# A change to a kernel

A Trainium2 kernel in Tile. Each change is traced through the code before it is run; then its result is given, and at the end why.

## The inputs

From the reference program:

~~~python
kernel_name = 'mk_macaron_d1_jaxref_r8_cac156'
_drawn_inputs = setup_inputs
def setup_inputs(seed: int=0):
    np.random.seed(seed)
    _w = jnp.asarray
    def _L0_attn_setup():
        import jax, jax.numpy as jnp
        import numpy as np
        B, M, D, H, K, V = (4, 256, 128, 16, 64, 64)
        key = jax.random.key(seed)
        ks = jax.random.split(key, 5)
        return {'x': jax.random.normal(ks[0], (B, M, D), dtype=jnp.float32), 'P_q': jax.random.normal(ks[1], (H, D, K), dtype=jnp.float32) * 0.02, 'P_k': jax.random.normal(ks[2], (H, D, K), dtype=jnp.float32) * 0.02, 'P_v': jax.random.normal(ks[3], (H, D, V), dtype=jnp.float32) * 0.02, 'P_o': jax.random.normal(ks[4], (H, D, V), dtype=jnp.float32) * 0.02}
    _L0_attn_in = _L0_attn_setup()
    def _L0_ffn_setup():
        import jax, jax.numpy as jnp
        import numpy as np
        B, S, H = (2, 256, 128)
        E, F, K = (64, 64, 8)
        G, TG = (8, 4)
        SCALE = 2.5
        F_SH = 64
        def _gate(x, gate_w, gate_bias):
            scores = jax.nn.sigmoid(x @ gate_w.T)
            sc = scores + gate_bias[None, :]
            T = x.shape[0]
            group_scores = jax.lax.top_k(sc.reshape(T, G, E // G), 2)[0].sum(-1)
            _, gidx = jax.lax.top_k(group_scores, TG)
            gmask = jnp.zeros((T, G), sc.dtype).at[jnp.arange(T)[:, None], gidx].set(1.0)
            smask = jnp.repeat(gmask, E // G, axis=1)
            masked = jnp.where(smask > 0, sc, -jnp.inf)
            _, tidx = jax.lax.top_k(masked, K)
            tw = jnp.take_along_axis(scores, tidx, axis=1)
            tw = tw / (tw.sum(-1, keepdims=True) + 1e-20)
            return (tidx, tw * SCALE)
        key = jax.random.key(seed)
        ks = jax.random.split(key, 9)
        def w(k, shape, fan_in):
            return jax.random.normal(k, shape, jnp.float32) / np.float32(np.sqrt(fan_in))
        return {'hidden_states': jax.random.normal(ks[0], (B, S, H), jnp.float32), 'gate_w': w(ks[1], (E, H), H), 'gate_bias': jax.random.normal(ks[2], (E,), jnp.float32) * 0.01, 'We_gate': w(ks[3], (E, H, F), H), 'We_up': w(ks[4], (E, H, F), H), 'We_down': w(ks[5], (E, F, H), F), 'Ws_gate': w(ks[6], (H, F_SH), H), 'Ws_up': w(ks[7], (H, F_SH), H), 'Ws_down': w(ks[8], (F_SH, H), F_SH)}
    _L0_ffn_in = _L0_ffn_setup()
    _d = {'L0_attn_x': _L0_attn_in['x'], 'L0_attn_P_q': _L0_attn_in['P_q'], 'L0_attn_P_k': _L0_attn_in['P_k'], 'L0_attn_P_v': _L0_attn_in['P_v'], 'L0_attn_P_o': _L0_attn_in['P_o'], 'L0_ffn_gate_w': _L0_ffn_in['gate_w'], 'L0_ffn_gate_bias': _L0_ffn_in['gate_bias'], 'L0_ffn_We_gate': _L0_ffn_in['We_gate'], 'L0_ffn_We_up': _L0_ffn_in['We_up'], 'L0_ffn_We_down': _L0_ffn_in['We_down'], 'L0_ffn_Ws_gate': _L0_ffn_in['Ws_gate'], 'L0_ffn_Ws_up': _L0_ffn_in['Ws_up'], 'L0_ffn_Ws_down': _L0_ffn_in['Ws_down']}
    _x0 = _d['L0_attn_x']
    _d['L0_attn_x'] = jax.random.normal(jax.random.fold_in(jax.random.key(seed), 1), (16, 256, 128), dtype=_x0.dtype)
    del _x0
    return _d
def setup_inputs(seed=0):
    import zlib
    import numpy as np
    out = dict(_drawn_inputs(seed))
    spreads = {}
    factors = {'L0_attn_P_q': 6.67, 'L0_attn_P_k': 8.0}
    for name, (base, spread) in spreads.items():
        noise = np.random.default_rng([zlib.crc32(name.encode()), seed]).standard_normal(out[name].shape)
        drawn = base * np.exp(spread * noise) if base else spread * noise
        out[name] = jnp.asarray(drawn.astype(out[name].dtype))
    for name, factor in factors.items():
        out[name] = (out[name] * factor).astype(out[name].dtype)
    return out
~~~

## The kernel

This version passes the check below. Parts that the changes do not touch are left out, as marked.

~~~python
from contextlib import ExitStack
import concourse.bass as bass
import concourse.tile as tile
from concourse import mybir
from concourse.bass import ds
from concourse.bass_types import dram_disjoint_views
from concourse.masks import make_identity
from concourse._compat import with_exitstack
F32 = mybir.dt.float32
F16 = mybir.dt.float16
BF16 = mybir.dt.bfloat16
I32 = mybir.dt.int32
AF = mybir.ActivationFunctionType
ALU = mybir.AluOpType
AX = mybir.AxisListType
ENG = mybir.EngineType
PSUM = bass.MemoryType.PSUM
P = 128
D = 128
B = 16
H = 16
NE = 64
G = 8
EPG = 8
SCALE = 2.5
EPS = 1e-5
NT = 32
CHUNKS = ((4, 12, 16), (16, 12, 4))
SIZES = sorted(CHUNKS[0], reverse=True)
SLOT = tuple(tuple(SIZES.index(n) if SIZES.count(n) == 1 else SIZES.index(n) + c[:i].count(n) for i, n in enumerate(c)) for c in CHUNKS)
START = tuple(tuple(sum(c[:i]) for i in range(len(c))) for c in CHUNKS)
NC = len(SIZES)
CTM = SIZES[0]
WS = 16.0
# ... lines 35 to 40 stand in the diff
def kernel_body(
    ctx: ExitStack,
    tc: tile.TileContext,
    x_in: bass.AP,
    P_q: bass.AP,
    P_k: bass.AP,
    P_v: bass.AP,
    P_o: bass.AP,
    gate_w: bass.AP,
    gate_bias: bass.AP,
    We_gate: bass.AP,
    We_up: bass.AP,
    We_down: bass.AP,
    Ws_gate: bass.AP,
    Ws_up: bass.AP,
    Ws_down: bass.AP,
    out: bass.AP,
):
    nc = tc.nc
    V, S, PE, GP = nc.vector, nc.scalar, nc.tensor, nc.gpsimd
    ctx.enter_context(tc.manual_schedule(engines={ENG.PE, ENG.DVE, ENG.Activation, ENG.Pool, ENG.SP}))
    const = ctx.enter_context(tc.tile_pool(name="const", bufs=1))
    wk = ctx.enter_context(tc.tile_pool(name="wk", bufs=2))
    rt = ctx.enter_context(tc.tile_pool(name="rt", bufs=1))
    ps = ctx.enter_context(tc.tile_pool(name="ps", bufs=2, space=PSUM))
    PSB = {"A": 2, "B": 2, "C": 2, "D": 1, "E": 1}
# ... lines 67 to 80 stand in the diff
        while gens or live:
            if gens and k <= 0 and gens[0][0]():
                live.append(gens.pop(0)[1])
# ... lines 84 to 90 stand in the diff
    xv = x_in.rearrange("b (c p) d -> p (b c) d", p=P)
    ov = out.rearrange("b (c p) d -> p (b c) d", p=P)
    def load_x(a, b):
        nc.sync.dma_start(out=X[:, a:b, :], in_=xv[:, a:b, :])
    load_x(0, CHUNKS[0][0])
    gwf = wk.tile([NE, D], F32, tag="xp", name="gwf", bufs=2)
    nc.sync.dma_start(out=gwf, in_=gate_w)
    idf = const.tile([P, P], F32, name="idf")
    make_identity(nc, idf)
    id16 = const.tile([P, P], F16, name="id16")
    V.tensor_copy(id16, idf)
    neg16 = const.tile([P, P], F16, name="neg16")
    V.tensor_scalar(neg16, idf, -1.0, None, ALU.mult)
    zrow = wk.tile([P, 256], F32, tag="yl", name="zrow", bufs=2)[:, 0:192]
    GP.memset(zrow, 0.0)
    cmask = const.tile([P, 2 * P], F32, name="cmask")
    GP.memset(cmask[:, :P], 0.0)
    GP.affine_select(cmask[:, P:], zrow[:, :P], pattern=[[-1, P]], compare_op=ALU.is_ge, fill=-BIG, base=0, channel_multiplier=1)
    onef = wk.tile([P, P], F32, tag="xn", name="onef", bufs=4)
    GP.memset(onef, 1.0)
    ones16 = const.tile([P, P], F16, name="ones16")
    V.tensor_copy(ones16, onef)
    trf = wk.tile([P, P], F32, tag="xn", name="trf", bufs=4)
    GP.affine_select(trf, onef, pattern=[[1, P]], compare_op=ALU.is_ge, fill=0.0, base=0, channel_multiplier=-1)
    tri16 = const.tile([P, P], F16, name="tri16")
    V.tensor_copy(tri16, trf)
    tnum = const.tile([P, 1], F32, name="tnum")
    GP.iota(tnum, pattern=[[0, 1]], base=0, channel_multiplier=1, allow_small_or_imprecise_dtypes=True)
    biasb = const.tile([P, NE], F32, name="biasb")
    XS = [nc.dram_tensor(f"xslots{c}", ((4 * n + 7) * P, 192), F32, kind="Internal").ap() for c, n in enumerate(SIZES)]
    YS = [nc.dram_tensor(f"yslots{c}", ((4 * n + 7) * P, D), F32, kind="Internal").ap() for c, n in enumerate(SIZES)]
    def clear_slots(c):
        nc.sync.dma_start(out=XS[c].rearrange("(p a) b -> p a b", p=P), in_=zrow.unsqueeze(1).to_broadcast([P, 4 * SIZES[c] + 7, 192]))
    XV = [dram_disjoint_views(XS[c][:, :], SIZES[c] * 4) for c in range(NC)]
    OG, OU, OD = 0, 1024, 2048
    WA = const.tile([P, G, 3072], F16, name="WA")
    WAd = WA[:, :, OD : OD + 1024].rearrange("p g (c t d) -> p g c t d", c=4, t=2)
    def split(dst_h, dst_l, src, scale=WS):
        S.activation(dst_h, src, AF.Copy, scale=scale)
        V.scalar_tensor_tensor(dst_l, src, scale, dst_h, ALU.mult, ALU.subtract)
    gw = const.tile([P, 2, NE], F16, name="gw")
# ... lines 132 to 138 stand in the diff
        nc.sync.dma_start(out=st[64:128, 128:256], in_=Ws_down)
        nc.sync.dma_start(out=biasb, in_=gate_bias.rearrange("(a e) -> a e", a=1).to_broadcast([P, NE]))
        yield
        pt = pst("D", [P, 512])
        PE.transpose(pt[:, :NE], gwf, idf[:NE, :NE])
        split(gw[:, 0, :], gw[:, 1, :], pt[:, :NE])
        yield
# ... lines 146 to 152 stand in the diff
        sts = []
        for k, (load, use) in enumerate(items):
            tag, bufs = stages[k % len(stages)]
            st = wk.tile([P, 512], F32, tag=tag, name="wst", bufs=bufs)
            load(st)
            sts.append((use, st))
            if len(sts) > AHEAD:
                use, st = sts.pop(0)
                use(st)
                yield
        for use, st in sts:
            use(st)
            yield
    def ffn_weights():
        down = We_down.rearrange("(g c t) f d -> t f g c d", g=G, c=4)
        def items(g):
            for o, w in ((OG, We_gate), (OU, We_up)):
                wv = w.rearrange("(g e) d f -> d g e f", g=G)[:, g]
                yield (lambda st, wv=wv: nc.sync.dma_start(out=st.rearrange("p (e f) -> p e f", e=EPG), in_=wv),
                       lambda st, o=o: split(WA[:, g, o : o + 512], WA[:, g, o + 512 : o + 1024], st))
# ... lines 173 to 177 left out
    wq = const.tile([P, 2, 1024], F16, name="wq")
    wkk = const.tile([P, 2, 1024], F16, name="wkk")
    wv_ = const.tile([P, 2, 1024], F16, name="wv_")
    wo = const.tile([P, 2, 8, 128], F16, name="wo")
    def attn_weights():
        def load(st, w, q):
            nc.sync.dma_start(out=st.rearrange("p (h k) -> p h k", h=8), in_=w.rearrange("h d k -> d h k")[:, q * 8 : q * 8 + 8, :])
        todo = [(w, dst, sc, q) for dst, w, sc in ((wq, P_q, WS), (wkk, P_k, WS), (wv_, P_v, 64.0), (wo, P_o, 64.0)) for q in range(2)]
        nxt = None
        for w, dst, sc, q in todo + [(None,) * 4]:
            if w is not None:
                st = wk.tile([P, 512], F32, tag="ob", name="wst", bufs=2)
                load(st, w, q)
            if nxt is not None:
                yield from nxt
            if w is None:
                return
            nxt = attn_split(st, dst, sc, q)
    def attn_split(st, dst, sc, q):
        if dst is wo:
            pt = pst("C", [P, 512])
            for j in range(4):
                PE.transpose(pt[:, j * 128 : j * 128 + 128], st[:, j * 128 : j * 128 + 128], idf)
            split(wo[:, 0, q * 4 : q * 4 + 4, :].rearrange("p a b -> p (a b)"), wo[:, 1, q * 4 : q * 4 + 4, :].rearrange("p a b -> p (a b)"), pt, sc)
        else:
            split(dst[:, 0, q * 512 : q * 512 + 512], dst[:, 1, q * 512 : q * 512 + 512], st, sc)
        yield
    def ln_stats(t0, n, tag, res):
        st = wk.tile([P, n, 6], F32, tag="lb", name="bn", bufs=2)
        mv = wk.tile([P, n, 2], F32, tag=tag + "m", name="mv", bufs=2)
        rs = wk.tile([P, n], F32, tag=tag + "r", name="rs", bufs=2)
# ... lines 209 to 226 stand in the diff
            xn = wk.tile([P, D], F32, tag=tag, name="xn", bufs=bufs)
            V.tensor_scalar(xn, X[:, t, :], mv[:, i, 0:1], rs[:, i : i + 1], ALU.subtract, ALU.mult)
            xns.append(xn)
        yield
        for (t, i, h, l), xn in zip(items, xns):
            S.copy(h, xn)
            GP.tensor_sub(l, xn, h)
    def tokens(t0, a, n, r16, th, tag, exp, scored):
        stats = []
        yield from ln_stats(t0 + a, n, "lf", stats)
        yield from normalize([(t0 + a + i, i, r16[:, a + i, 0:128], r16[:, a + i, 128:256]) for i in range(n)], *stats)
        yield
        yield
        pt = pst(tag, [P, n, 2, 128], F16)
        for i in range(n):
            for k in range(2):
                PE.transpose(pt[:, i, k, :], r16[:, a + i, k * 128 : k * 128 + 128], id16)
        xT = wk.tile([P, n, 2, 128], F16, tag="xTr", name="xTr", bufs=1)
        S.copy(xT, pt)
        yield
        pl = pst(tag, [P, n, NE])
        for i in range(n):
            PE.matmul(pl[:, i, :], xT[:, i, 0, :], gw[:, 0, :], start=True, stop=False)
            PE.matmul(pl[:, i, :], xT[:, i, 1, :], gw[:, 0, :], start=False, stop=False)
            PE.matmul(pl[:, i, :], xT[:, i, 0, :], gw[:, 1, :], start=False, stop=True)
        S.activation(th, pl, AF.Tanh, scale=0.5 / WS)
        scored[0] = a + n
        yield
        pg = pst(tag, [P, n, 128])
        for i in range(n):
            PE.matmul(pg[:, i, :], xT[:, i, 0, :], wsg[:, 0, :], start=True, stop=False)
            PE.matmul(pg[:, i, :], xT[:, i, 1, :], wsg[:, 0, :], start=False, stop=False)
            PE.matmul(pg[:, i, :], xT[:, i, 0, :], wsg[:, 1, :], start=False, stop=True)
        s = wk.tile([P, n, 64], F32, tag="ss", name="ss", bufs=1)
        hm = wk.tile([P, n, 64], F32, tag="sh", name="sh", bufs=1)
        if exp:
            S.activation(s, pg[:, :, 0:64], AF.Tanh, scale=0.5 / WS)
            V.scalar_tensor_tensor(s, s, 1.0, pg[:, :, 0:64], ALU.add, ALU.mult)
            V.scalar_tensor_tensor(hm, s, 0.5 / WS, pg[:, :, 64:128], ALU.mult, ALU.mult)
        else:
            S.activation(s, pg[:, :, 0:64], AF.Silu, scale=1.0 / WS)
            V.tensor_mul(hm, pg[:, :, 64:128], s)
        yield
        ph = pst(tag, [P, 2, 128])
        for j in range(n // 2):
            PE.transpose(ph[:, j, :], hm[:, 2 * j : 2 * j + 2, :].rearrange("p a b -> p (a b)"), idf)
        hh = wk.tile([P, 2, 128], F16, tag="shh", name="shh", bufs=1)
        hl = wk.tile([P, 2, 128], F16, tag="shl", name="shl", bufs=1)
        S.copy(hh[:, : n // 2], ph[:, : n // 2])
        V.tensor_sub(hl[:, : n // 2], ph[:, : n // 2], hh[:, : n // 2])
        yield
        for k in range(2):
            r = slice(64 * k, 64 * k + 64)
            py = pst(tag, [P, n // 2, 128])
            for j in range(n // 2):
                PE.matmul(py[:, j, :], hh[r, j, :], wsd[r, 0, :], start=True, stop=False)
                PE.matmul(py[:, j, :], hl[r, j, :], wsd[r, 0, :], start=False, stop=False)
                PE.matmul(py[:, j, :], hh[r, j, :], wsd[r, 1, :], start=False, stop=True)
            xs = X[:, t0 + a + k : t0 + a + n : 2, :]
            V.scalar_tensor_tensor(xs, py, YSC, xs, ALU.mult, ALU.add)
            yield
    def choose(th, HT, rows, sel):
# ... lines 289 to 352 stand in the diff
        while held.get(xc % 2) not in gone:
            yield
        held[xc % 2] = f, c
# ... lines 356 to 362 stand in the diff
            for a, n in parts:
                while scored[0] < a + n:
# ... lines 365 to 378 stand in the diff
        ci = rt.tile([P, G], I32, tag="r20", name="ci")
        V.tensor_scalar(ci, pc, 127.0, None, ALU.add)
        V.tensor_scalar(ci, ci, 7, None, ALU.logical_shift_right)
        nt = rt.tile([P, G], F32, tag="r23", name="nt")
        V.tensor_copy(nt, ci)
        end = rt.tile([P, G], F32, tag="r22", name="end")
        V.tensor_tensor_scan(end, cmask[:, :G], nt, 0.0, ALU.add, ALU.add)
        first = rt.tile([P, G], F16, tag="r19", name="first")
        V.tensor_sub(first, end, nt)
        yield
        pr = pst(tags[0], [P, CT, G])
        PE.matmul(pr, tri16, sel, start=True, stop=False)
        for t in range(CT - 1):
            PE.matmul(pr[:, t + 1 :, :], ones16, sel[:, t, :].unsqueeze(1).to_broadcast([P, CT - 1 - t, G]), start=False, stop=False)
        PE.matmul(pr, ones16, first.unsqueeze(1).to_broadcast([P, CT, G]), start=False, stop=True)
        sl = rt.tile([P, CT, G], F32, tag="r13", name="sl")
        V.tensor_tensor(sl, pr, sel, ALU.mult)
        yield
        s8 = rt.tile([P, CT, G], F32, tag="r12", name="s8")
        for t in range(CT):
            V.max(s8[:, t, :], sl[:, t, :])
        ix = rt.tile([P, CT, 4], I32, tag="ix", name="ix", bufs=4)
        V.tensor_scalar(ix, s8[:, :, 0:4], -1.0, None, ALU.add)
        moves.append(scatter(rows, ix, XV[xc], CT, (f, c)))
        yield
        cmp = rt.tile([P, G - 1], F32, tag="r8", name="cmp")
        V.tensor_scalar(cmp, end[:, : G - 1], tnum, None, ALU.is_le)
        te = rt.tile([P, 1], F32, tag="r18", name="te")
        V.tensor_reduce(te, cmp, AX.X, ALU.add)
        yield
        pe = pst(tags[0], [1, P])
        PE.transpose(pe, te, idf)
        gid = rt.tile([1, P], I32, tag="gid", name="gid", bufs=3)
        V.tensor_copy(gid, pe)
        res.extend((ix, gid))
        yield
    through = [NT, 0]
    gone, held = {None: True}, {}
    def scatter(rows, ix, xv, CT, key):
        for t in range(CT):
            for k in range(4):
                GP.indirect_dma_start(
                    out=xv[t * 4 + k],
                    out_offset=bass.IndirectOffsetOnAxis(ap=ix[:, t, k : k + 1], axis=0),
                    in_=rows[:, t, :],
                    in_offset=None,
                )
                if t == CT - 1 and k == 3:
                    gone[key] = True
                yield
    def load_ids(gid, t4):
        got = []
        for e in (ENG.PE, ENG.DVE):
            _, v = nc.values_load_multi_w_load_instructions(
                gid[0:1, t4 : t4 + 4], engines=[e], min_val=0, max_val=G - 1,
                skip_runtime_bounds_check_because="a group's index by construction")
            got.append(v)
        return got
    def experts(f, start, done, after):
        tiles = [(c, t) for c, n in enumerate(CHUNKS[f]) for t in range(4 * n + 7)]
        NTL = len(tiles)
        blk, st = {}, {}
        def fetch(k):
            c, t = tiles[k]
            xsv = XS[SLOT[f][c]].rearrange("(t p) w -> p t w", p=P)
            n = min(4, 4 * CHUNKS[f][c] + 7 - t)
            gv, gs_ = load_ids(start(c), t)
            xr = wk.tile([P, 2, 4 * P], F16, tag="xr", name="xr", bufs=4)
# ... lines 447 to 462 stand in the diff
                for n, (m, w) in enumerate(((0, o), (0, o + 512), (1, o))):
                    PE.matmul(pp, xr[:, m, i * P : i * P + P], W(k, w, 512), start=n == 0, stop=n == 2)
            s = wk.tile([P, 512], F32, tag="s", name="s", bufs=3)
# ... lines 466 to 475 stand in the diff
                h16 = wk.tile([P, 2, 512], F16, tag="h16", name="h16", bufs=3)
                S.copy(h16[:, 0, :], st["h", k])
                st["h16", k] = h16
        def low(k):
            if ("h", k) in st:
                h, h16 = st.pop(("h", k)), st.pop(("h16", k))
                (V if moves else GP).tensor_sub(h16[:, 1, :], h, h16[:, 0, :])
                hT = wk.tile([P, 8, P], F16, tag="hT", name="hT", bufs=4)
                nc.sync.dma_start_transpose(out=hT, in_=h16.rearrange("p a b -> p (a b)"))
                st["hT", k] = hT
        def down(u):
            hT = st.pop(("hT", u))
            py = pst("C", [P, 256])
            for q in range(4):
                PE.matmul(py, hT[:, q, :], W(u, OD + q * 256, 256), start=q == 0, stop=False)
            for q in range(4):
                PE.matmul(py[:, 0:128], hT[:, 4 + q, :], W(u, OD + q * 256, 128), start=False, stop=q == 3)
            yl = wk.tile([P, 256], F32, tag="yl", name="yl", bufs=2)
            S.activation(yl, py, AF.Copy, scale=YSC)
            st["yl", u] = yl
        def close(u):
# ... lines 497 to 503 stand in the diff
            if i == 3 or n == last:
                ysv = YS[SLOT[f][c]].rearrange("(t p) w -> p t w", p=P)
                nc.sync.dma_start(out=ysv[:, n - i : n + 1, :], in_=ys[:, : i + 1, :])
            if n == last:
                done(c)
        for i in range(-4, NTL + LAG + 1):
            if 0 <= i + 4 < NTL and tiles[i + 4][1] % 4 == 0:
                fetch(i + 4)
            close(i - LAG - 1)
            if 0 <= i < NTL:
                gate_up(i)
            else:
                low(i - 2)
                high(i - 1)
            if LAG <= i < NTL + LAG:
                down(i - LAG)
            if i >= 0:
                after(i, i - NTL)
    def combine(c, f, ix):
        CT, t0 = CHUNKS[f][c], START[f][c]
        for _ in range(6):
            yield
        for a in range(0, CT, 4):
            n = min(4, CT - a)
            for k in range(4):
                for t in range(a, a + n):
                    GP.indirect_dma_start(
                        out=X[:, t0 + t, :],
                        out_offset=None,
                        in_=YS[SLOT[f][c]][:, :],
# ... lines 534 to 537 left out
            if f:
                later.append((t0 + a, t0 + a + n))
                if a:
                    store()
        while f and later:
            store()
    later = []
    def store():
        a, b = later.pop(0)
        nc.sync.dma_start(out=ov[:, a:b, :], in_=X[:, a:b, :])
    vones = []
    for i in range(2):
        vt = const.tile([P, 2, H, 65], F16, name=f"vh{i}")
        V.memset(vt[:, :, :, 64:65], 1.0)
        vones.append(vt)
    QS = 1.0 / (8.0 * WS * WS)
    seq, pair = {}, {}
    astats = {}
    def prelude(b):
        if b % 4 == 0:
            astats[b // 4] = []
            yield from ln_stats(2 * b, 8, "la", astats[b // 4])
            yield
        xa = wk.tile([P, 2, 2, 128], F16, tag="xa", name="xa", bufs=1)
        j = 2 * (b % 4)
# ... lines 563 to 579 stand in the diff
        PE.matmul(pvf, xh, wv_[:, 0, js], start=True, stop=False)
        PE.matmul(pvf, xh, wv_[:, 1, js], start=False, stop=False)
        PE.matmul(pvf, xl, wv_[:, 0, js], start=False, stop=True)
        a = vones[b % 2][:, n, j * 8 : j * 8 + 8, 0:64]
        S.copy(a, pv)
        pair["v"] = pv, a, vl
    def values_rest():
        pv, a, vl = pair.pop("v")
        PE.matmul(pv, neg16, a, start=False, stop=True, skip_group_check=True)
        S.copy(vl, pv)
    def queries(p):
        b, hp = divmod(p, PPB)
        xT = seq[b, "x"]
        pq = pst("A", [P, 2, 256])
        hs = slice(hp * 128, hp * 128 + 128)
        for k, w in enumerate((wq, wkk)):
# ... lines 596 to 605 stand in the diff
        pls = [pst("B", [P, 384]) for _ in range(2)]
        for m in range(2):
            ms, ns = slice(m * 128, m * 128 + 128), slice(0, 128 + m * 128)
            for n, (qa, ka) in enumerate(((qh, qh), (qh, ql), (ql, qh))):
                for j in range(2):
                    r = slice(64 * j, 64 * j + 64)
                    o = pls[j][:, 0:128] if m == 0 else pls[j][:, 128:384]
                    PE.matmul(o, qa[r, 0, ms], ka[r, 1, ns], start=n == 0, stop=n == 2)
        lgs = []
        for j in range(2):
            lg = wk.tile([P, 384], F32, tag="t1", name="lg", bufs=3)
            nb = wk.tile([P, 2], F32, tag="nb", name="nb", bufs=6)
            for m in range(2):
# ... lines 619 to 692 stand in the diff
            p = i - lag
            return 0 <= p < NP and (not odd or p % 2)
# ... lines 695 to 720 stand in the diff
        through[1] = n
    def begin():
        hops.append(prelude(0))
        yield
    def ffn(f, after):
        def start(c):
            while not res[f][c]:
                advance(hops, 1)
            while moves and (f, c) not in gone:
                advance(moves, 1)
            return res[f][c][1]
        def done(c):
            moves.append(combine(c, f, res[f][c][0]))
            if not f and c == 1:
                moves.append(begin())
        experts(f, start, done, after)
    lr, w = load_router(), ffn_weights()
    next(lr)
    load_x(CHUNKS[0][0], 16)
# ... lines 740 to 768 stand in the diff
    def after1(i, over):
        if over < 0:
# ... lines 771 to 783 stand in the diff
        'L0_ffn_We_gate', 'L0_ffn_We_up', 'L0_ffn_We_down', 'L0_ffn_Ws_gate', 'L0_ffn_Ws_up', 'L0_ffn_Ws_down']
_OUTS = [((16, 256, 128), 'float32')]
def kernel(**inputs):
    import numpy as _np
    import concourse.bacc as _bacc
    import concourse.tile as _tile
    from concourse import mybir as _mybir
    from concourse.bass_utils import run_bass_kernel_spmd as _run
    nc = _bacc.Bacc("TRN2", target_bir_lowering=False, num_devices=1)
    arrays, args = {}, []
    for name in _INS:
        a = _np.ascontiguousarray(inputs[name])
        arrays[f"in_{name}_dram"] = a
        args.append(nc.dram_tensor(f"in_{name}_dram", a.shape, _mybir.dt.from_np(a.dtype), kind="ExternalInput").ap())
    for i, (shape, dtype) in enumerate(_OUTS):
        dt = _mybir.dt.from_np(_np.dtype(dtype))
        args.append(nc.dram_tensor(f"out_{i}_dram", shape, dt, kind="ExternalOutput").ap())
    with _tile.TileContext(nc) as tc:
        kernel_body(tc, *args)
# ... lines 803 to 805 left out
~~~

## The check

Each version is built for the chip and then run in the instruction-level simulator with its race detector on. The run must end, and the outputs must be finite and agree with the reference within bounds. A version can fail by a data race, a semaphore race, a deadlock, NaN or inf, wrong values, a read of memory that it has not written, or a refusal by the build. The simulator fills memory that was never written with NaN and refuses most reads of bytes that still belong to an earlier tile. Tile gives a tile its slot at its first write; tiles of one tag take their slots in the order in which the code first writes them, while other ready work may be reordered; a deadlock over slots is found when the kernel is built.

## Change 1, to the kernel above

~~~diff
--- before.py
+++ after.py
@@ -35,6 +35,8 @@
 YSC = 0.5 / (WS * WS)
 BIG = 1.0e30
 LAG = 5
+PACE = 7
+W0 = 5
 NP = B * H // 2
 PPB = H // 2
 @with_exitstack
@@ -67,14 +69,26 @@
     def pst(tag, shape, dt=F32):
         return ps.tile(shape, dt, tag=tag, name="ps" + tag, bufs=PSB[tag])
     hops, moves = [], []
+    due = [0]
     def advance(q, n):
         while n > 0 and q:
-            if next(q[0], q) is q:
+            x = next(q[0], q)
+            if x is q:
                 q.pop(0)
+            elif x is None:
+                n -= 1
+    def slot(n=1):
+        while n > 0 and due[0] > 0 and hops:
+            x = next(hops[0], hops)
+            if x is hops:
+                hops.pop(0)
+            elif x is None:
+                due[0] -= 1
             else:
                 n -= 1
     def tick(nh, nm):
-        advance(hops, nh)
+        advance(hops, due[0])
+        due[0] = nh
         advance(moves, nm)
     def stagger(gens, gap):
         live, k, gens = [], 0, list(gens)
@@ -84,7 +98,12 @@
                 k = gap
             k -= 1
             for g in list(live):
-                if next(g, live) is live:
+                x = "d"
+                while x == "d":
+                    x = next(g, live)
+                    if x == "d":
+                        yield x
+                if x is live:
                     live.remove(g)
             yield
     X = const.tile([P, NT, D], F32, name="X")
@@ -132,7 +151,7 @@
     wsg = const.tile([P, 2, 128], F16, name="wsg")
     wsd = const.tile([P, 2, 128], F16, name="wsd")
     def load_router():
-        st = wk.tile([P, 512], F32, tag="yg", name="wst", bufs=2)
+        st = wk.tile([P, 512], F32, tag="ob", name="wst", bufs=2)
         nc.sync.dma_start(out=st[:, 0:64], in_=Ws_gate)
         nc.sync.dma_start(out=st[:, 64:128], in_=Ws_up)
         nc.sync.dma_start(out=st[0:64, 128:256], in_=Ws_down)
@@ -146,7 +165,7 @@
         split(wsg[:, 0, :], wsg[:, 1, :], st[:, 0:128])
         yield
         split(wsd[:, 0, :], wsd[:, 1, :], st[:, 128:256])
-    stages = ("yg", 2), ("xr", 4), ("ys", 3), ("s", 3), ("h", 3)
+    stages = ("xr", 4), ("ys", 5), ("s", 3), ("h", 3), ("t1", 3)
     stages = [t for k in range(4) for t in stages if k < t[1]]
     AHEAD = 8
     def staged(items):
@@ -209,18 +228,26 @@
         res.extend((mv, rs))
         for i in range(n):
             V.bn_stats(st[:, i, :], X[:, t0 + i, :])
+            yield "d"
             V.bn_aggr(mv[:, i, :], st[:, i, :])
+            yield "d"
             if i % 4 == 3:
                 yield
         w = wk.tile([P, 4, n], F32, tag="lw", name="lw", bufs=1)
         v, yi, a, b = (w[:, k, :] for k in range(4))
         V.tensor_scalar(v, mv[:, :, 1], EPS, None, ALU.add)
+        yield "d"
         V.tensor_scalar(yi.bitcast(I32), v.bitcast(I32), 1, None, ALU.logical_shift_right)
+        yield "d"
         V.tensor_scalar(rs.bitcast(I32), yi.bitcast(I32), -1.0, float(0x5F3759DF), ALU.mult, ALU.add)
+        yield "d"
         for _ in range(3):
             V.tensor_mul(a, rs, rs)
+            yield "d"
             V.scalar_tensor_tensor(b, a, -0.5, v, ALU.mult, ALU.mult)
+            yield "d"
             V.scalar_tensor_tensor(rs, b, 1.5, rs, ALU.add, ALU.mult)
+            yield "d"
     def normalize(items, mv, rs, tag="xn", bufs=4):
         xns = []
         for t, i, _, _ in items:
@@ -289,64 +316,81 @@
         N = HT * G
         sg = th
         V.tensor_scalar(sg, th, 0.5, 0.5, ALU.mult, ALU.add)
+        yield "d"
         sc = rt.tile([P, N, EPG], F32, tag="r2", name="sc")
         sc3 = sc.rearrange("p (t g) e -> p t (g e)", t=HT)
         V.tensor_tensor(sc3, sg, biasb.unsqueeze(1).to_broadcast([P, HT, NE]), ALU.add)
-        yield
+        yield "d"
         mm = rt.tile([P, 2, N, 4], F32, tag="r17", name="mm")
         mx, mn = mm[:, 0], mm[:, 1]
         V.tensor_tensor(mx, sc[:, :, 0:4], sc[:, :, 4:8], ALU.max)
+        yield "d"
         V.tensor_tensor(mn, sc[:, :, 0:4], sc[:, :, 4:8], ALU.min)
+        yield "d"
         mq = rt.tile([P, 4, N, 2], F32, tag="r0", name="mq")
         m2, n2, l2 = mq[:, 0], mq[:, 1], mq[:, 2]
         V.tensor_tensor(m2, mx[:, :, 0:2], mx[:, :, 2:4], ALU.max)
+        yield "d"
         V.tensor_tensor(n2, mx[:, :, 0:2], mx[:, :, 2:4], ALU.min)
-        yield
+        yield "d"
         V.tensor_tensor(l2, mn[:, :, 0:2], mn[:, :, 2:4], ALU.max)
+        yield "d"
         V.tensor_tensor(l2, l2, n2, ALU.max)
+        yield "d"
         m1 = rt.tile([P, N], F32, tag="r8", name="m1")
         n1 = rt.tile([P, N], F32, tag="r9", name="n1")
         V.tensor_tensor(m1, m2[:, :, 0], m2[:, :, 1], ALU.max)
+        yield "d"
         V.tensor_tensor(n1, m2[:, :, 0], m2[:, :, 1], ALU.min)
+        yield "d"
         l1 = rt.tile([P, N], F32, tag="r10", name="l1")
         V.tensor_tensor(l1, l2[:, :, 0], l2[:, :, 1], ALU.max)
+        yield "d"
         V.tensor_tensor(l1, l1, n1, ALU.max)
+        yield "d"
         gs = rt.tile([P, HT, G], F32, tag="r11", name="gs")
         V.tensor_tensor(gs.rearrange("p t g -> p (t g)"), m1, l1, ALU.add)
-        yield
+        yield "d"
         g8 = rt.tile([P, HT, G], F32, tag="r12", name="g8")
         for t in range(HT):
             V.max(g8[:, t, :], gs[:, t, :])
+            yield "d"
         V.memset(g8[:, :, 4:8], -2.0 * BIG)
-        yield
+        yield "d"
         gr = rt.tile([P, HT, G], F32, tag="r13", name="gr")
         for t in range(HT):
             V.match_replace(gr[:, t, :], g8[:, t, :], gs[:, t, :], -BIG)
-        yield
+            yield "d"
         gbig = rt.tile([P, N], F32, tag="r10", name="gbig")
         self = sel.rearrange("p t g -> p (t g)")
         V.tensor_scalar(self, gr.rearrange("p t g -> p (t g)"), -0.5 * BIG, None, ALU.is_lt)
+        yield "d"
         V.tensor_scalar(gbig, self, 2.0 * BIG, -BIG, ALU.mult, ALU.add)
+        yield "d"
         mk = rt.tile([P, N, EPG], F32, tag="r0", name="mk")
         V.tensor_tensor(mk, sc, gbig.unsqueeze(2).to_broadcast([P, N, EPG]), ALU.min)
+        yield "d"
         mk3 = mk.rearrange("p (t g) e -> p t (g e)", t=HT)
-        yield
         e8 = rt.tile([P, HT, 8], F32, tag="r9", name="e8")
         mr = rt.tile([P, HT, NE], F32, tag="r17", name="mr")
         for t in range(HT):
             V.max(e8[:, t, :], mk3[:, t, :])
+            yield "d"
             V.match_replace(mr[:, t, :], e8[:, t, :], mk3[:, t, :], -2.0 * BIG)
-            if t % 4 == 3:
-                yield
+            yield "d"
         V.scalar_tensor_tensor(mr, mr, -1.5 * BIG, sg, ALU.is_lt, ALU.mult)
+        yield "d"
         ws = rt.tile([P, HT], F32, tag="r18", name="ws")
         V.tensor_reduce(ws, mr, AX.X, ALU.add)
-        yield
+        yield "d"
         V.tensor_scalar(ws, ws, 1e-20, None, ALU.add)
+        yield "d"
         V.reciprocal(ws, ws)
+        yield "d"
         V.tensor_scalar(ws, ws, SCALE, None, ALU.mult)
+        yield "d"
         V.tensor_tensor(rows, mr, ws.unsqueeze(2).to_broadcast([P, HT, NE]), ALU.mult)
-        yield
+        yield "d"
     def route(c, f, res, tags, gap, exp):
         t0, CT, xc = START[f][c], CHUNKS[f][c], SLOT[f][c]
         ST = 4 * CT + 7
@@ -356,7 +400,7 @@
         rows = rt.tile([P, CT, 192], F32, tag=f"rows{xc % 2}", name="rows", bufs=1)
         r16 = rows[:, :, 0:128].bitcast(F16)
         sel = rt.tile([P, CT, G], F16, tag="r15", name="sel")
-        th = rt.tile([P, CT, NE], F32, tag="th", name="th")
+        th = rows[:, :, 128:192]
         parts = [(a, min(4, CT - a)) for a in range(0, CT, 4)]
         scored = [0]
         def choices():
@@ -365,14 +409,17 @@
                     yield
                 yield from choose(th[:, a : a + n, :], n, rows[:, a : a + n, 128:192], sel[:, a : a + n, :])
         ch = choices()
-        more = True
-        for _ in stagger(
+        for x in stagger(
             [(lambda a=a, n=n: through[f] >= t0 + a + n, tokens(t0, a, n, r16, th[:, a : a + n, :], tags[k % len(tags)], exp, scored))
              for k, (a, n) in enumerate(parts)], gap):
-            more = more and next(ch, ch) is not ch
-            yield
-        if more:
-            yield from ch
+            if x is None:
+                for _ in range(PACE):
+                    if next(ch, None) is None:
+                        break
+                    yield "d"
+            yield x
+        for k, x in enumerate(ch):
+            yield x if k % PACE else None
         pc = pst(tags[0], [P, G])
         for t in range(CT):
             PE.matmul(pc, ones16, sel[:, t, :], start=t == 0, stop=t == CT - 1)
@@ -447,16 +494,15 @@
             nc.sync.dma_start_transpose(out=xr[:, :, : n * P], in_=XS[SLOT[f][c]][t * P : (t + n) * P, 0:128].bitcast(F16))
             cw = wk.tile([P, 4, NE], F32, tag="cw", name="cw", bufs=2)
             nc.sync.dma_start(out=cw[:, :n, :], in_=xsv[:, t : t + n, 128:192])
-            ys = wk.tile([P, 4, 128], F32, tag="ys", name="ys", bufs=3)
-            blk[c, t // 4] = (gv, xr, (cw, gs_), ys)
+            blk[c, t // 4] = (gv, xr, (cw, gs_))
         def block(k):
             c, t = tiles[k]
             return blk[c, t // 4], t % 4
         def W(k, o, w):
-            (gv, _, _, _), i = block(k)
+            (gv, _, _), i = block(k)
             return WA[:, ds(gv[i], 1), o : o + w].rearrange("p a b -> p (a b)")
         def gate_up(k):
-            (_, xr, cw, _), i = block(k)
+            (_, xr, cw), i = block(k)
             pg = pst("A", [P, 512])
             pu = pst("B", [P, 512])
             for o, pp in ((OG, pg), (OU, pu)):
@@ -466,10 +512,13 @@
             S.activation(s, pg, AF.Silu, scale=1.0 / WS)
             t1 = wk.tile([P, EPG, 64], F32, tag="t1", name="t1", bufs=3)
             V.tensor_mul(t1.rearrange("p a b -> p (a b)"), pu, s)
+            slot(2)
             low(k - 2)
+            slot(2)
             high(k - 1)
             h = wk.tile([P, EPG, 64], F32, tag="h", name="h", bufs=3)
             V.tensor_tensor(h, t1, cw[0][:, i, ds(cw[1][i] * EPG, EPG)].unsqueeze(2).to_broadcast([P, EPG, 64]), ALU.mult)
+            slot(2)
             st["h", k] = h.rearrange("p a b -> p (a b)")
         def high(k):
             if ("h", k) in st:
@@ -497,7 +546,10 @@
             if ("yl", u) not in st:
                 return
             yl = st.pop(("yl", u))
-            (_, _, _, ys), i = block(u)
+            i = tiles[u][1] % 4
+            if i == 0:
+                st["ys"] = wk.tile([P, 4, 128], F32, tag="ys", name="ys", bufs=5)
+            ys = st["ys"]
             V.tensor_add(ys[:, i, :], yl[:, 0:128], yl[:, 128:256])
             c, n = tiles[u]
             last = 4 * CHUNKS[f][c] + 6
@@ -563,17 +615,13 @@
         yield from normalize([(2 * b + i, j + i, xa[:, 0, i, :], xa[:, 1, i, :]) for i in range(2)], *astats[b // 4], tag="xp", bufs=2)
         yield
         yield
-        pt = pst("E", [P, 4, 128], F16)
-        for k in range(2):
-            for i in range(2):
-                PE.transpose(pt[:, 2 * k + i, :], xa[:, k, i, :], id16)
         xT = wk.tile([P, 2, 256], F16, tag="xTa", name="xTa")
-        S.copy(xT.rearrange("p a b -> p (a b)"), pt.rearrange("p a b -> p (a b)"))
+        nc.sync.dma_start_transpose(out=xT.rearrange("p a (b c) -> p (a b) c", b=2), in_=xa.rearrange("p a b c -> p (a b c)"))
         seq[b, "x"] = xT
     def values(b, n, j):
         xT = seq[b, "x"]
-        seq[b, n, j] = vl = wk.tile([P, 8, 64], F16, tag="vl", name="vl", bufs=5)
-        pv = pst("E" if b and n == 0 else "A", [P, 8, 64])
+        seq[b, n, j] = vl = wk.tile([P, 8, 64], F16, tag="vl", name="vl", bufs=4)
+        pv = pst("D", [P, 8, 64])
         pvf = pv.rearrange("p a b -> p (a b)")
         xh, xl = xT[:, 0, n * 128 : n * 128 + 128], xT[:, 1, n * 128 : n * 128 + 128]
         js = slice(j * 512, j * 512 + 512)
@@ -596,10 +644,14 @@
             PE.matmul(pq[:, k, :], w[:, 0, hs], xT[:, 0, :], start=True, stop=False)
             PE.matmul(pq[:, k, :], w[:, 0, hs], xT[:, 1, :], start=False, stop=False)
             PE.matmul(pq[:, k, :], w[:, 1, hs], xT[:, 0, :], start=False, stop=True)
-        qh = wk.tile([P, 2, 256], F16, tag="qh", name="qh", bufs=1)
-        ql = wk.tile([P, 2, 256], F16, tag="ql", name="ql", bufs=1)
+        pair[p, "pq"] = pq
+    def queries_split(p):
+        pq = pair.pop((p, "pq"))
+        qh = wk.tile([P, 2, 256], F16, tag="qh", name="qh", bufs=2)
+        ql = wk.tile([P, 2, 256], F16, tag="ql", name="ql", bufs=2)
         S.copy(qh, pq)
         V.tensor_sub(ql, pq, qh)
+        slot()
         pair[p, "q"] = qh, ql
     def scores(p):
         qh, ql = pair.pop((p, "q"))
@@ -619,74 +671,64 @@
                 o = slice(0, 128) if m == 0 else slice(128, 384)
                 V.tensor_tensor_reduce(
                     lg[:, o], pls[j][:, o], cmask[:, 128 - m * 128 :], -QS, BIG, ALU.add, ALU.min, nb[:, m : m + 1])
+                slot()
             lgs.append((lg, nb))
         pair[p, "l"] = lgs
-    def exponents(p):
-        prs = []
-        for j, (lg, nb) in enumerate(pair.pop((p, "l"))):
-            pr = wk.tile([P, 384], F32, tag=("s", "h")[j], name="pr", bufs=3)
-            for m in range(2):
-                o = slice(0, 128) if m == 0 else slice(128, 384)
-                S.activation(pr[:, o], lg[:, o], AF.Exp, bias=nb[:, m : m + 1], scale=-1.0)
-            prs.append(pr)
-        pair[p, "p"] = prs
+    def exponents(p, j):
+        lg, nb = pair[p, "l"][j]
+        pr = wk.tile([P, 384], F32, tag=("s", "h")[j], name="pr", bufs=3)
+        for m in range(2):
+            o = slice(0, 128) if m == 0 else slice(128, 384)
+            S.activation(pr[:, o], lg[:, o], AF.Exp, bias=nb[:, m : m + 1], scale=-1.0)
+        pair[p, "p", j] = pr
+    PHE = S.copy, V.tensor_copy
     def turn_weights(p):
-        prs = pair.pop((p, "p"))
-        phs = []
+        prs = [pair.pop((p, "p", j)) for j in range(2)]
+        p16 = wk.tile([P, 2, 2, 384], F16, tag="h16", name="p16", bufs=3)
         for j in range(2):
-            pT = pst("C", [P, 384])
-            for k in range(3):
-                PE.transpose(pT[:, k * 128 : k * 128 + 128], prs[j][:, k * 128 : k * 128 + 128], idf)
-            ph = wk.tile([P, 384], F16, tag="ph", name="ph", bufs=3)
-            pL = wk.tile([P, 384], F16, tag="pL", name="pL", bufs=3)
-            S.copy(ph, pT)
-            V.tensor_sub(pL, pT, ph)
-            phs.append((ph, pL))
-        pair[p, "t"] = phs
+            PHE[j](p16[:, 0, j, :], prs[j])
+            GP.tensor_sub(p16[:, 1, j, :], prs[j], p16[:, 0, j, :])
+        pT = wk.tile([P, 2, 6, P], F16, tag="hT", name="pT", bufs=4)
+        nc.sync.dma_start_transpose(out=pT.rearrange("p a b c -> p (a b) c"), in_=p16.rearrange("p a b c -> p (a b c)"))
+        pair[p, "t"] = pT
     def average(p):
         b, hp = divmod(p, PPB)
-        phs = pair.pop((p, "t"))
+        pT = pair.pop((p, "t"))
         vh, vl = vones[b % 2], [seq[b, n, hp // 4] for n in range(2)]
-        po = pst("D", [P, 2, 2, 65])
+        po = pst("C", [P, 2, 2, 65])
         for j in range(2):
             h = hp * 2 + j
-            ph, pL = phs[j]
             for m in range(2):
                 for n in range(m + 1):
-                    cs = slice((m + n) * 128, (m + n) * 128 + 128)
-                    PE.matmul(po[:, m, j, :], ph[:, cs], vh[:, n, h, :], start=n == 0, stop=False)
-                    PE.matmul(po[:, m, j, 0:64], ph[:, cs], vl[n][:, h % 8, :], start=False, stop=False)
-                    PE.matmul(po[:, m, j, :], pL[:, cs], vh[:, n, h, :], start=False, stop=n == m)
+                    ph, pL = (pT[:, k, 3 * j + m + n, :] for k in range(2))
+                    PE.matmul(po[:, m, j, :], ph, vh[:, n, h, :], start=n == 0, stop=False)
+                    PE.matmul(po[:, m, j, 0:64], ph, vl[n][:, h % 8, :], start=False, stop=False)
+                    PE.matmul(po[:, m, j, :], pL, vh[:, n, h, :], start=False, stop=n == m)
         if hp % 2 == 0:
             seq[b, "ob", hp // 2] = wk.tile([P, 2, 2, 2, 64], F32, tag="ob", name="ob", bufs=2)
         rc = wk.tile([P, 2, 2], F32, tag="rc", name="rc", bufs=2)
         V.reciprocal(rc, po[:, :, :, 64])
+        slot()
         V.tensor_tensor(seq[b, "ob", hp // 2][:, hp % 2], po[:, :, :, 0:64], rc.unsqueeze(3).to_broadcast([P, 2, 2, 64]), ALU.mult)
     def turn_out(p):
         b, hp = divmod(p, PPB)
-        if hp == 1:
-            seq[b, "oh"] = [wk.tile([P, 8, 128], F16, tag="xr", name="oh", bufs=4) for _ in range(2)]
-            seq[b, "ol"] = [wk.tile([P, 8, 128], F16, tag="ys", name="ol", bufs=3) for _ in range(2)]
-        pt = pst("A", [P, 2, 2, 128])
-        for m in range(2):
-            for k in range(2):
-                PE.transpose(pt[:, m, k, :], seq[b, "ob", hp // 2][:, k, m].rearrange("p a b -> p (a b)"), idf)
-        oh, ol = ([t[:, hp - 1 : hp + 1, :] for t in seq[b, k]] for k in ("oh", "ol"))
-        for m in range(2):
-            S.copy(oh[m], pt[:, m])
-        for m in range(2):
-            V.tensor_sub(ol[m], pt[:, m], oh[m])
+        o = seq.pop((b, "ob", hp // 2)).rearrange("p k m j v -> p (k m j v)")
+        o16 = wk.tile([P, 2, 512], F16, tag="o16", name="o16", bufs=1)
+        V.tensor_copy(o16[:, 0, :], o)
+        GP.tensor_sub(o16[:, 1, :], o, o16[:, 0, :])
+        seq[b, "o", hp // 2] = oT = wk.tile([P, 2, 2, 2, P], F16, tag="ys", name="oT", bufs=5)
+        nc.sync.dma_start_transpose(out=oT.rearrange("p a k m c -> p (a k m) c"), in_=o16.rearrange("p a c -> p (a c)"))
     def project(b, m):
-        oh, ol = seq[b, "oh"][m], seq[b, "ol"][m]
-        py = pst("E", [P, 128])
+        py = pst("DE"[m], [P, 128])
         for k in range(8):
-            PE.matmul(py, oh[:, k, :], wo[:, 0, k, :], start=k == 0, stop=False)
-            PE.matmul(py, oh[:, k, :], wo[:, 1, k, :], start=False, stop=False)
-            PE.matmul(py, ol[:, k, :], wo[:, 0, k, :], start=False, stop=k == 7)
+            oh, ol = (seq[b, "o", k // 2][:, a, k % 2, m, :] for a in range(2))
+            PE.matmul(py, oh, wo[:, 0, k, :], start=k == 0, stop=False)
+            PE.matmul(py, oh, wo[:, 1, k, :], start=False, stop=False)
+            PE.matmul(py, ol, wo[:, 0, k, :], start=False, stop=k == 7)
         xs = X[:, 2 * b + m, :]
         V.scalar_tensor_tensor(xs, py, 1.0 / 4096.0, xs, ALU.mult, ALU.add)
         finished(2 * b + m + 1)
-    ALAST = NP + 7
+    ALAST = NP + 8
     pre = []
     def attention_step(i):
         def on(lag, odd=False):
@@ -695,26 +737,31 @@
         b = i // PPB + 1
         if b < B and i % PPB == (1 if b % 4 else 0):
             pre.append(prelude(b))
-        if on(4):
-            average(i - 4)
+        if on(0):
+            queries(i)
         if on(3):
             turn_weights(i - 3)
+            slot()
+        if on(0):
+            queries_split(i)
+        if on(2):
+            exponents(i - 2, 0)
+            exponents(i - 2, 1)
+        if on(1):
+            scores(i - 1)
+        if on(8) and i % PPB == 7:
+            for m in range(2):
+                project(i // PPB - 1, m)
+        if on(6):
+            average(i - 6)
+            slot()
+        if on(6, True):
+            turn_out(i - 6)
         if "v" in pair:
             values_rest()
-        for m in range(2):
-            if on(6 + m) and (i - 6 - m) % PPB == PPB - 1:
-                project((i - 6 - m) // PPB, m)
-        if on(2):
-            exponents(i - 2)
-        if on(1):
-            scores(i - 1)
-        if on(0):
-            queries(i)
-        advance(hops, 1)
-        if on(5, True):
-            turn_out(i - 5)
-        if on(0) and i % PPB < 4:
-            values(i // PPB, i % 2, i % PPB // 2)
+        if on(2) and i % 2 == 0:
+            b, k = divmod((i - 2) // 2, 4)
+            values(b, k % 2, k // 2)
         advance(pre, 1)
     res = [[[] for _ in SIZES] for _ in range(2)]
     def finished(n):
@@ -740,29 +787,29 @@
     clear_slots(SLOT[0][0])
     ra = route(0, 0, res[0][0], ("C", "B"), 3, False)
     rb = route(1, 0, res[0][1], ("A", "E"), 3, False)
-    END = object()
+    q = [lr]
+    advance(q, 1 << 20)
+    ra, w, rb = [ra], [w], [rb]
     k = 0
-    while ra or lr or w or rb:
-        if lr and next(lr, END) is END:
-            lr = None
-        if ra and next(ra, END) is END:
-            ra = None
-        if k >= 8 and w and next(w, END) is END:
-            w = None
-            for c in range(1, NC):
-                clear_slots(SLOT[0][c])
-            load_x(16, NT)
-        if k >= 12 and rb and next(rb, END) is END:
-            rb = None
+    while ra:
+        advance(ra, 1)
+        if k >= W0:
+            advance(w, 1)
         k += 1
-        if ra is None:
-            advance(moves, 2)
-    hops.append(route(2, 0, res[0][2], ("C", "B"), 3, False))
+    while w:
+        advance(w, 1)
+        advance(rb, 1)
+        advance(moves, 2)
+    for c in range(1, NC):
+        clear_slots(SLOT[0][c])
+    load_x(16, NT)
+    hops.extend(rb)
+    hops.append(route(2, 0, res[0][2], ("D", "E"), 3, False))
     hops.append(attn_weights())
     def after0(i, over):
         if over >= 0:
             attention_step(over)
-            tick(0, 3)
+            tick(1, 2)
         else:
             tick(1, 2)
     ffn(0, after0)
@@ -771,13 +818,13 @@
             a = i + AT
             if a < ALAST + 1:
                 attention_step(a)
-            tick(a > ALAST, 2)
+            tick(1, 2)
     AT = NP
     for c in range(NC):
-        hops.append(route(c, 1, res[1][c], ("E",) if c == 0 else ("C", "B"), 6 if c == 0 else 3, c == 0))
+        hops.append(route(c, 1, res[1][c], ("E",) if c < 2 else ("D", "E"), 6 if c < 2 else 3, c < 2))
     for i in range(LAG + 1, NP):
         attention_step(i)
-        tick(0, 3)
+        tick(1, 1 + (i % 4 == 0))
     ffn(1, after1)
     advance(moves, 1 << 20)
 _INS = ['L0_attn_x', 'L0_attn_P_q', 'L0_attn_P_k', 'L0_attn_P_v', 'L0_attn_P_o', 'L0_ffn_gate_w', 'L0_ffn_gate_bias',
~~~

### Trace

1. The diff in order.
   - `PACE`, `W0` and `due` are added. `advance`, `slot`, `tick` and `stagger` learn a "d" yield: one Vector op per step.
   - The `load_router` staging moves from tag `yg` to `ob`. `stages` drops `yg`, raises `ys` to 5 and adds `t1`.
   - `ln_stats` and `choose` yield "d" after each op. `route` takes `th` as `rows[:, :, 128:192]` and paces `ch`.
   - `fetch` no longer makes `ys`; `close` does, with bufs 5. `gate_up` gains `slot(2)` calls.
   - `prelude` replaces PE transposes in bank E with a DMA transpose. `values` moves `pv` to PSUM tag `D`, and `vl` goes from 5 to 4 bufs.
   - `queries` splits in two, with `qh`/`ql` at bufs 2.
   - `exponents` is per head. `turn_weights` uses `p16` (tag `h16`) and `pT` (tag `hT`) through DMA transpose. `average` uses PSUM `C`. `turn_out` uses `o16` and `oT` (tag `ys`). `project` uses PSUM `D` for m=0 and `E` for m=1.
   - `attention_step` is reordered with new lags, and `ALAST` is NP+8. The start-up loop and route tags change.

2. Generator protocol. Can "d" confuse a consumer? `stagger` loops `while x == "d"`, yielding it on, and tests `x is live` afterwards. `route` treats None from `stagger` as a step and pulls up to 7 items from `ch`; `next(ch, None) is None` covers both waiting and exhaustion. After `stagger` ends, every part is scored, so the `while scored[0] < a + n` test in `choices` cannot spin. `advance` counts only None and pops at the end. This closes.

3. `th` aliasing `rows[:, :, 128:192]`. `tokens` writes `th` by Tanh. `choose` rewrites it as `sg`, then `scalar_tensor_tensor(mr, mr, ..., sg, ...)` reads it, and only then does `tensor_tensor(rows, mr, ...)` write the same columns. `r16` covers columns 0:128 and is disjoint. The last read of `sg` precedes the overwrite on the same dependency-tracked tile, so the alias is sound.

4. Tag sizes. `p16` is 2·2·384·2 = 3072 B in `h16`, which held 2048 B: +3072 over 3 bufs. `pT` is 3072 B in `hT`, 4 bufs: +4096. `ys` gains two bufs: +4096. `qh`/`ql` add 2048 and `o16` adds 2048, for a sum of 15360. Removed: `yg` 4096, `ph`/`pL` 4608, `vl` 1024, `th` 16·64·4 = 4096, for 13824. The growth is 1536 B on a total that cannot be formed here; no finding rests on it.

5. Attention SBUF order. Is each `oT` written before `project` reads it? For b=0 the pairs p=1,3,5,7 turn out at steps 7,9,11,13, and `project(0, m)` runs at step 15. The `vl` ring of 4: the `vl` of `values(1,0,0)`, first written by `values_rest` at step 11, reuses the slot of `(0,0,0)`, last read by `average(3)` at step 9. The `vl` of `values(1,0,1)`, first written by `values_rest` at step 15, reuses the slot of `(0,0,1)`, last read by `average(7)` at step 13. Both rings close. The `lg` tiles of `scores(i-1)` are read one step later by `exponents`, which stands before the next `scores`; 3 bufs suffice for that.

6. DMA transposes. `xa`, `p16`, `o16` and `h16` are all F16 and all issued by `nc.sync`, one stream. The Trainium skill's DMA page requires a 2-byte dtype, an SBUF destination and HWDGE issue, and warns about two transposing streams. One issuing engine keeps that warning away.

7. PSUM tags. `PSB` is unchanged: A, B and C have 2, D and E have 1, eight banks in all. Who holds a bank across a yield or a step? `values` does: it writes `pv = pst("D", [P, 8, 64])`, copies `a`, then stores `pair["v"] = pv, a, vl`. The accesses `PE.matmul(pv, neg16, a, start=False, ...)` and `S.copy(vl, pv)` come later, in `values_rest`. So the only D bank is held from `values` until `values_rest` of the next `attention_step`.

8. Do the routes touch D in that window? `route(2, 0, ..., ("D", "E"))` must finish before `start(2)` of `ffn(0)`, while attention steps start at `over >= 0`, after all tiles are gated. `route(2, 1, ...)` waits for `through[1] >= 32`, which comes from `project(15, 1)` at step 135; the last `values` is at step 128 (on(2): 126) and its rest at step 129. `load_router` drains before any of this. Neither route collides.

9. Does `project` touch D in that window? Its line is `py = pst("DE"[m], [P, 128])`, so m=0 takes D. In the new `attention_step` the order is queries, turn_weights, queries_split, exponents, scores, then `if on(8) and i % PPB == 7: project(...)`, then average, turn_out, then `if "v" in pair: values_rest()`, then `values` on even steps.
   - First trips: step 2 calls `values(0,0,0)`, D held. Step 3 has no project, `values_rest` frees D. Steps 4/5 and 6/7 repeat this; at step 7, on(8) is false (p = -1), so no project.
   - Step 14: on(2) holds with p=12 and 14 is even, so `divmod(6, 4)` = (1, 2) gives `values(1, 0, 1)`. `pv` sits in D and `pair["v"]` is set.
   - Step 15: on(8) holds with p=7 and 15 % 8 = 7. `project(0, 0)` runs first: `pst("D")`, and its first matmul needs the D slot. `values_rest` for step 14's `pv` comes later in the same step.

10. Can that order resolve itself? The slot of `pv` is released after its last accessors, the `neg16` matmul and `S.copy(vl, pv)`. The matmul is coded behind `project`'s 24 matmuls per m, and `tc.manual_schedule(engines={ENG.PE, ...})` includes PE, so TensorE takes them in code order. The Trainium skill's TensorE page also states that matmuls stay in program order, with only weight loads pulled ahead. `py`'s first matmul thus waits for the release of `pv`, and that release waits for a matmul behind it on the same queue. D has one buffer, so no second slot breaks the cycle. The old order ran `values_rest` before `project`, with `project` in E.

11. Middle and last trips: the same occurs at steps 23, 31 and so on, whenever step i-1 called `values`; for i=127, step 126 does so. At step 135 nothing is pending. So the cycle stands on nearly every block, the first at step 15.

12. Remaining places. `pq` in A is held only inside one step, with two buffers. `po` in C is consumed before another is needed. `PHE` uses Scalar and Vector copies into SBUF, and `GP.tensor_sub` works on SBUF only, so the GpSimd rule on PSUM is kept.

13. Weighing: the slot cycle in D follows from fixed code order with one buffer and is independent of timing. The SBUF growth is small and unproven as a fault. The forecast is a deadlock over the D slot, found as the kernel is built.

Verdict before the run: it deadlocks (chance of passing: 5 in 100).

### Result

The version deadlocked.

~~~text
DeadlockException: Deadlock detected!
Tile psD_8871 (needed by I-8872, InstMatmult from kernel.py::725) is waiting for a slot of tag 'D' of pool 'ps' (bufs=1); all of that tag's slots are held by psD_8817.
If the tiles on a line above must be live at the same time, raise bufs= for their tag or give some of them another tag.
  line 848, in kernel: with _tile.TileContext(nc) as tc:
~~~

## Trying a fix

Steps 9 and 10 found it: psD_8871, needed by I-8872 at kernel.py::725, is `py` of `project`; psD_8817, the holder of tag D with bufs=1, is the pending `pv`. The repair here finishes `pv` before `project`; moving `values_rest` keeps both tags as the change wants.

~~~diff
--- before.py
+++ after.py
@@ -750,4 +750,6 @@
         if on(1):
             scores(i - 1)
+        if "v" in pair:
+            values_rest()
         if on(8) and i % PPB == 7:
             for m in range(2):
@@ -758,6 +760,4 @@
         if on(6, True):
             turn_out(i - 6)
-        if "v" in pair:
-            values_rest()
         if on(2) and i % 2 == 0:
             b, k = divmod((i - 2) // 2, 4)
~~~

At step 15 the `neg16` matmul and `S.copy(vl, pv)` now precede the first matmul into `py`, so the only D slot can be released. `values` still comes last, after `project`. The `vl` ring keeps its order: the rest at step 11 reuses a tile last read at step 9, that at step 15 one last read at step 13. No space is added. A fault hidden behind the deadlock, in another ring, remains the main risk. Chance of passing: 85 in 100.

The patched version passed the check.

The run confirms that finishing `pv` before `project` lifts the deadlock; the patched version was not run on a chip. The patch cures the fault and keeps both tags. It gives up only the later place of the rest, behind `average` and `turn_out`. Calling `project` after `values_rest` is another place to mend, not run. "`values` still comes last" is loose: `advance(pre, 1)` follows it.

## Why change 1 failed

The rule is that the first write of a tile waits for a free slot of its tag, and with one buffer that means the release of the tag's previous tile. That release must not depend on work that is ordered behind the waiting write. Here `PSB` gives D one buffer, and the message names the waiting tile and the holder. Because `manual_schedule` lists PE, code order decides whether that release can come. Before the change `project` used only E, and `values_rest` stood ahead of it in the step.

On a chip. The build stops while the instructions are being ordered, so no program exists and nothing reaches a chip.

The trace in hindsight. Steps 7, 9 and 10 hold and decided the case, and the trips of step 11 agree with the code. The sums of step 4, 15360 and 13824 bytes, come out the same on a recount. Its words that no total can be formed are too strong: the diff prints most of the lines missing from the listing, only twelve lines are left out altogether, and the printed tiles could have been summed as a lower bound. The patched version keeps the `th` alias, the new buffer counts and the DMA transposes, so the doubts in steps 3, 4 and 6 closed as the trace said, as far as the simulator tells.

To carry over. When a tile moves to another tag, or the order of the calls in a software-pipelined step changes, check whether the tag has a free slot for each tile that is first written between another tile's opening and its last access, which may stand in a later step. With one buffer no such tile may come in between if the other tile's last access depends on work that is ordered behind the new tile's first write.
